# Flamingo block: gated causal cross-attention and ternary-weight quantised feed-forward

A Trainium2 kernel in raw Bass, and a series of changes to it. Each change is traced through the code, then its result is given.

A first `nc.Block()` transposes and splits the attention weights, rounds the feed-forward weights to ternary values and fills the constants. The second block runs one software pipeline on five queues: `walk` visits two sections per pair of sequences, and a section holds projections for the next pair, attention for one sequence, and the output projection, feed-forward and down projection of the three sequences before it. Single buffers such as `v_sb`, `k_blk`, `x_in` and `c_in` are refilled for each pair, and PSUM banks 4 to 7 are shared by several stages. Counting semaphores order the queues against one another: a producer attaches `then_inc` to its last instruction, and `c.tile(back)` and `c.pair(back)` give most of the counts that consumers wait for.

## The inputs

The reference program's inputs, by name, type and shape:

~~~text
x: float32 [128, 128, 256]
ctx_1024: float32 [128, 128, 256]
g_xattn: float32 [1]
g_ffn: float32 [1]
L0_xattn_Wq: float32 [256, 256]
L0_xattn_bq: float32 [256]
L0_xattn_Wk: float32 [256, 256]
L0_xattn_bk: float32 [256]
L0_xattn_Wv: float32 [256, 256]
L0_xattn_bv: float32 [256]
L0_xattn_Wo: float32 [256, 256]
L0_xattn_bo: float32 [256]
L0_ffn_w_gate: float32 [1024, 256]
L0_ffn_w_up: float32 [1024, 256]
L0_ffn_w_down: float32 [256, 1024]
~~~

## The kernel

This version passes the check below.

~~~python
import concourse.bass as bass
from concourse import mybir
from contextlib import ExitStack
F32 = mybir.dt.float32
F32R = mybir.dt.float32r
F16 = mybir.dt.float16
BF16 = mybir.dt.bfloat16
ALU = mybir.AluOpType
ACT = mybir.ActivationFunctionType
AX = mybir.AxisListType
P = 128
BANK = 512
HI, LO = 0, 1
TERMS = ((HI, HI), (LO, HI), (HI, LO))
LN_EPS = 1e-5
QUANT_MIN = 1e-5
QMAX = 127.0
ROUND16 = 1536.0
ROUND32 = 12582912.0
MASKED = -1e30
def flamingo_block(nc, x, ctx_in, g_x, g_f, wq, bq, wk, bk, wv, bv, wo, bo, w_gate, w_up, w_down, out):
    N_SEQ, T, D = x.shape
    INNER = w_gate.shape[0]
    HEADS, HD = 16, D // 16
    DC = D // P
    IC = INNER // P
    HPC = P // HD
    VW = 32
    HALF = INNER // 2
    PAIRS = N_SEQ // 2
    assert T == P and DC == 2 and HALF == BANK and PAIRS > 6
    SCALE = float(HD) ** -0.5
    es = ExitStack()
    with es:
        def sb(name, shape, dt=F32):
            return es.enter_context(nc.sbuf_tensor(name, shape, dt))
        def sem(name):
            return es.enter_context(nc.semaphore(name))
        psum = es.enter_context(nc.psum_tensor("psum", [P, 8 * BANK], F32))
        def bank(b, n=1):
            return psum[:, b * BANK:(b + n) * BANK]
        ident = sb("ident", [P, P])
        ident16 = sb("ident16", [P, P], F16)
        identb = sb("identb", [P, P], BF16)
        ones = sb("ones", [P, P])
        causal = sb("causal", [P, 4 * P], BF16)
        minus_half = sb("minus_half", [P, 1])
        w_nat = sb("w_nat", [P, 4, DC, D])
        w_t = [sb(f"w_t{n}", [P, 2, DC, D], F32R) for n in range(4)]
        wo_f = sb("wo_f", [P, DC, D])
        g_nat = sb("g_nat", [P, 3, 2 * INNER])
        g_tern = sb("g_tern", [P, 3, 2 * INNER], F16)
        wg_t = sb("wg_t", [P, DC, INNER], F16)
        wu_t = sb("wu_t", [P, DC, INNER], F16)
        wd_t = sb("wd_t", [P, IC, D], F16)
        bq_c = sb("bq_c", [P, DC])
        bk_c = sb("bk_c", [P, DC])
        bv_c = sb("bv_c", [P, DC])
        bv_b = sb("bv_b", [P, DC, P])
        bo_b = sb("bo_b", [P, D])
        bo_eff = sb("bo_eff", [P, D])
        gates = sb("gates", [P, 2])
        tgates = sb("tgates", [P, 2])
        wabs = sb("wabs", [P, 3])
        wmean = sb("wmean", [P, 3])
        wscale = sb("wscale", [P, 3])
        cst = sb("cst", [P, 4])
        x_in = sb("x_in", [P, 2, D])
        c_in = sb("c_in", [P, 2, D])
        xb = sb("xb", [P, 2, D])
        x_res = sb("x_res", [P, 2, D])
        xn = sb("xn", [P, 2, D])
        x_f = sb("x_f", [P, DC * 2 * P])
        xn_t = sb("xn_t", [P, 2, DC, 2 * P], F32R)
        c_f = sb("c_f", [P, DC * 2 * P])
        c_t = sb("c_t", [P, 2, DC, 2 * P], F32R)
        q_f = sb("q_f", [P, DC * 2 * P])
        q_t = sb("q_t", [P, 2, DC, 2, P], F32R)
        k_f = sb("k_f", [P, DC * 2 * P])
        k_t = sb("k_t", [P, 2, DC, 2, P], F32R)
        k_blk = sb("k_blk", [P, 2, DC, 2, HPC, P], F32R)
        v_sb = sb("v_sb", [P, 2, HEADS, VW])
        prob = sb("prob", [P, HEADS, P])
        prob_t = sb("prob_t", [P, HEADS, P])
        o_raw = sb("o_raw", [P, 4 * P])
        o_n = sb("o_n", [P, D])
        o_t = sb("o_t", [P, 2, DC, P], F32R)
        row_max = sb("row_max", [P, HEADS])
        row_rcp = sb("row_rcp", [P, HEADS])
        x1 = sb("x1", [P, 2, D])
        xc = sb("xc", [P, D])
        xq = sb("xq", [P, D], F16)
        xq_t = sb("xq_t", [P, DC, P], F16)
        th = sb("th", [P, 2, HALF])
        gu = sb("gu", [P, 2, HALF])
        h = sb("h", [P, 2, HALF])
        hq = sb("hq", [P, INNER], F16)
        h_t = sb("h_t", [P, INNER], F16)
        y = sb("y", [P, 2, D])
        st1 = sb("st1", [P, 2, 6])
        mv1 = sb("mv1", [P, 2, 2])
        ln1 = sb("ln1", [P, 2, 3])
        st2 = sb("st2", [P, 6])
        mv2 = sb("mv2", [P, 2])
        ln2 = sb("ln2", [P, 4])
        sm = sb("sm", [P, 2, 16])
        w_in = [sem(f"w_in{n}") for n in range(4)]
        g_in = [sem(f"g_in{n}") for n in range(3)]
        b_in = sem("b_in")
        made = sem("made")
        w_tr = sem("w_tr")
        w_hi = sem("w_hi")
        w_lo = sem("w_lo")
        tg_done = sem("tg_done")
        bvb_done = sem("bvb_done")
        wof_done = sem("wof_done")
        bo_mm = sem("bo_mm")
        dset = sem("dset")
        abs_done = sem("abs_done")
        abs_mm = sem("abs_mm")
        tern = sem("tern")
        g_tr = sem("g_tr")
        g_ev = sem("g_ev")
        with nc.Block() as block:
            @block.sync
            def _(sp):
                for n, w in enumerate((wq, wk, wv, wo)):
                    sp.dma_start(w_nat[:, n], w.rearrange("(c p) i -> p c i", p=P)).then_inc(w_in[n], 16)
                for n, w in enumerate((w_gate, w_up)):
                    sp.dma_start(g_nat[:, n, :].rearrange("p (c i) -> p c i", i=D),
                                 w.rearrange("(c p) i -> p c i", p=P)).then_inc(g_in[n], 16)
                sp.dma_start(g_nat[:, 2, :].rearrange("p (c i) -> p c i", i=INNER),
                             w_down.rearrange("(c p) i -> p c i", p=P)).then_inc(g_in[2], 16)
            @block.scalar
            def _(act):
                with nc.allow_non_contiguous_dma(reason="a few hundred bias values"):
                    for dst, src in ((bq_c, bq), (bk_c, bk), (bv_c, bv)):
                        act.dma_start(dst[:, :], src.rearrange("(c p) -> p c", p=P)).then_inc(b_in, 16)
                act.dma_start(bo_b[:, :], bo.rearrange("(a d) -> a d", a=1).to_broadcast((P, D))).then_inc(b_in, 16)
                for n, g in enumerate((g_x, g_f)):
                    act.dma_start(gates[:, n:n + 1], g.rearrange("(a d) -> a d", a=1).to_broadcast((P, 1))).then_inc(b_in, 16)
                act.wait_ge(b_in, 6 * 16)
                nc.scalar.activation(tgates[:, :], gates[:, :], ACT.Tanh).then_inc(tg_done, 1)
                act.wait_ge(tg_done, 1)
                for n in range(4):
                    act.wait_ge(w_tr, n + 1)
                    nc.scalar.activation(w_t[n][:, HI].rearrange("p c o -> p (c o)"), bank(n), ACT.Identity,
                                         scale=(SCALE, 1.0, 1.0, tgates[:, 0:1])[n]).then_inc(w_hi, 1)
            @block.gpsimd
            def _(pool):
                nc.gpsimd.memset(ones[:, :], 1.0).then_inc(made, 1)
                nc.gpsimd.memset(causal[:, :], 0.0).then_inc(made, 1)
                pool.wait_ge(made, 2)
                nc.gpsimd.affine_select(out=ident[:, :], in_=ones[:, :], compare_op=ALU.is_equal, fill=0.0, base=0,
                                        pattern=[[1, P]], channel_multiplier=-1).then_inc(made, 1)
                pool.wait_ge(made, 3)
                nc.gpsimd.tensor_copy(ident16[:, :], ident[:, :])
                nc.gpsimd.tensor_copy(identb[:, :], ident[:, :])
                nc.gpsimd.affine_select(out=causal[:, :].rearrange("p (a k) -> p a k", a=4),
                                        in_=causal[:, :].rearrange("p (a k) -> p a k", a=4),
                                        compare_op=ALU.is_ge, fill=MASKED, base=0,
                                        pattern=[[0, 4], [-1, P]], channel_multiplier=1)
                nc.gpsimd.memset(minus_half[:, :], -0.5)
                nc.gpsimd.memset(k_blk[:, :, :, :, :, :].bitcast(F32), 0.0)
                nc.gpsimd.memset(v_sb[:, :, :, HD:VW], 0.0).then_inc(made, 1)
                pool.wait_ge(made, 4)
                nc.gpsimd.memset(v_sb[:, :, :, HD:HD + 1], 1.0).then_inc(made, 1)
            @block.tensor
            def _(pe):
                pe.wait_ge(made, 4)
                for n in range(4):
                    pe.wait_ge(w_in[n], 16)
                    for ic in range(DC):
                        for oc in range(DC):
                            at = n * BANK + ic * D + oc * P
                            last = nc.tensor.transpose(psum[:, at:at + P], w_nat[:, n, oc, ic * P:(ic + 1) * P], ident[:, :])
                    last.then_inc(w_tr, 1)
                pe.wait_ge(bvb_done, 1)
                pe.wait_ge(wof_done, 1)
                for ic in range(DC):
                    last = nc.tensor.matmul(bank(4)[:, 0:D], bv_b[:, ic, :], wo_f[:, ic, :], start=ic == 0, stop=ic == DC - 1)
                last.then_inc(bo_mm, 1)
                pe.wait_ge(abs_done, 3)
                nc.tensor.matmul(bank(5)[:, 0:3], ones[:, :], wabs[:, :], start=True, stop=True).then_inc(abs_mm, 1)
                for n in range(3):
                    pe.wait_ge(tern, n + 1)
                    if n == 1:
                        pe.wait_ge(w_lo, 4)
                        pe.wait_ge(wof_done, 1)
                    b0 = (6, 0, 2)[n]
                    dst = bank(b0, 2).bitcast(F16)
                    for k in range(IC):
                        for c in range(DC):
                            if n < 2:
                                src, at = g_tern[:, n, k * D + c * P:k * D + (c + 1) * P], c * INNER + k * P
                            else:
                                src, at = g_tern[:, n, c * INNER + k * P:c * INNER + (k + 1) * P], k * D + c * P
                            last = nc.tensor.transpose(dst[:, at:at + P], src, ident16[:, :])
                    last.then_inc(g_tr, 1)
            @block.vector
            def _(dve):
                steps = [0]
                def link(ins):
                    steps[0] += 1
                    ins.then_inc(dset, 1)
                    dve.wait_ge(dset, steps[0])
                dve.wait_ge(b_in, 6 * 16)
                link(nc.vector.tensor_scalar(bq_c[:, :], bq_c[:, :], SCALE, None, ALU.mult))
                nc.vector.tensor_copy(bv_b[:, :, :], bv_c[:, :].unsqueeze(2).to_broadcast((P, DC, P))).then_inc(bvb_done, 1)
                for n in range(3):
                    dve.wait_ge(g_in[n], 16)
                    nc.vector.tensor_reduce(out=wabs[:, n:n + 1], in_=g_nat[:, n, :], axis=AX.X, op=ALU.add,
                                            apply_absolute_value=True).then_inc(abs_done, 1)
                for n in range(4):
                    dve.wait_ge(w_hi, n + 1)
                    lo, hi = (w_t[n][:, part].rearrange("p c o -> p (c o)") for part in (LO, HI))
                    nc.vector.scalar_tensor_tensor(out=lo, in0=bank(n), scalar=(SCALE, 1.0, 1.0, tgates[:, 0:1])[n],
                                                   in1=hi.bitcast(F32), op0=ALU.mult, op1=ALU.subtract).then_inc(w_lo, 1)
                nc.vector.tensor_scalar(wo_f[:, :, :].rearrange("p c o -> p (c o)"), bank(3), tgates[:, 0:1], None,
                                        ALU.mult).then_inc(wof_done, 1)
                dve.wait_ge(bo_mm, 1)
                nc.vector.scalar_tensor_tensor(out=bo_eff[:, :], in0=bo_b[:, :], scalar=tgates[:, 0:1],
                                               in1=bank(4)[:, 0:D], op0=ALU.mult, op1=ALU.add)
                dve.wait_ge(abs_mm, 1)
                link(nc.vector.tensor_scalar(wmean[:, :], bank(5)[:, 0:3], 1.0 / (INNER * D), QUANT_MIN, ALU.mult, ALU.max))
                link(nc.vector.reciprocal(wscale[:, :], wmean[:, :]))
                link(nc.vector.tensor_scalar(cst[:, 0:1], wmean[:, 0:1], 0.5 / QMAX, None, ALU.mult))
                link(nc.vector.tensor_scalar(cst[:, 1:2], cst[:, 0:1], wmean[:, 1:2], 1.0 / QMAX, ALU.mult, ALU.mult))
                link(nc.vector.tensor_scalar(cst[:, 2:3], wmean[:, 2:3], tgates[:, 1:2], 1.0 / QMAX, ALU.mult, ALU.mult))
                for n in range(3):
                    v = g_nat[:, n, :]
                    link(nc.vector.tensor_scalar(v, v, wscale[:, n:n + 1], 1.0, ALU.mult, ALU.min))
                    link(nc.vector.tensor_scalar(v, v, -1.0, ROUND32, ALU.max, ALU.add))
                    nc.vector.tensor_scalar(g_tern[:, n, :], v, -ROUND32, None, ALU.add).then_inc(tern, 1)
                for n, dst in enumerate((wg_t, wu_t, wd_t)):
                    dve.wait_ge(g_tr, n + 1)
                    nc.vector.tensor_copy(dst[:, :, :].rearrange("p a b -> p (a b)"),
                                          bank((6, 0, 2)[n], 2).bitcast(F16)).then_inc(g_ev, 1)
                dve.wait_ge(g_ev, 3)
        x_ld, c_ld, kb_ld = sem("x_ld"), sem("c_ld"), sem("kb_ld")
        y_st = [sem("y_st0"), sem("y_st1")]
        ctx_cp, k_cp, xn_cp, q_cp = sem("ctx_cp"), sem("k_cp"), sem("xn_cp"), sem("q_cp")
        res_ok = sem("res_ok")
        ctx_tr, ctx_hi, ctx_lo = sem("ctx_tr"), sem("ctx_hi"), sem("ctx_lo")
        ln1_st = sem("ln1_st")
        ln1_ag = sem("ln1_ag")
        ln1_sm = sem("ln1_sm")
        ln1_rs = sem("ln1_rs")
        xn_ok = sem("xn_ok")
        xn_tr, xn_hi, xn_lo = sem("xn_tr"), sem("xn_hi"), sem("xn_lo")
        k_mm, k_hi, k_lo = sem("k_mm"), sem("k_hi"), sem("k_lo")
        q_mm, q_hi, q_lo = sem("q_mm"), sem("q_hi"), sem("q_lo")
        v_mm, v_ok = sem("v_mm"), sem("v_ok")
        xb_ok = sem("xb_ok")
        s_mm = [sem("s_mm0"), sem("s_mm1")]
        s_max = [sem("s_max0"), sem("s_max1")]
        s_sub = sem("s_sub")
        s_exp = [sem("s_exp0"), sem("s_exp1")]
        p_tr = [sem("p_tr0"), sem("p_tr1")]
        p_ok = [sem("p_ok0"), sem("p_ok1")]
        pv_mm = [sem("pv_mm0"), sem("pv_mm1")]
        o_ok = sem("o_ok")
        on_tr, on_rc, on_ok = sem("on_tr"), sem("on_rc"), sem("on_ok")
        ot_tr, ot_hi, ot_lo = sem("ot_tr"), sem("ot_hi"), sem("ot_lo")
        xo_mm, x1_ok = sem("xo_mm"), sem("x1_ok")
        ln2_st, ln2_ag, ln2_sm, ln2_rs, xc_ok = sem("ln2_st"), sem("ln2_ag"), sem("ln2_sm"), sem("ln2_rs"), sem("xc_ok")
        xs_1, xs_2, xs_3, xs_4 = sem("xs_1"), sem("xs_2"), sem("xs_3"), sem("xs_4")
        xq_ok, xq_tr, xqt_ok = sem("xq_ok"), sem("xq_tr"), sem("xqt_ok")
        gu_mm = [sem("gu_mm0"), sem("gu_mm1")]
        th_ok = [sem("th_ok0"), sem("th_ok1")]
        gu_ok = [sem("gu_ok0"), sem("gu_ok1")]
        h_ok = [sem("h_ok0"), sem("h_ok1")]
        hs_0, hs_1, hs_2, hs_3, hs_4, hs_5 = (sem(f"hs_{n}") for n in range(6))
        hq_ok, h_tr, ht_ok = sem("hq_ok"), sem("h_tr"), sem("ht_ok")
        dn_mm, y_ok = sem("dn_mm"), sem("y_ok")
        S_B = [bank(0, 2), bank(2, 2)]
        GATE, UP = bank(4), bank(5)
        DOWN = bank(7)[:, 0:D]
        XQ16 = bank(4).bitcast(F16)
        T16 = bank(5).bitcast(F16)
        IN_T, B6, B7 = bank(4), bank(6), bank(7)
        OT_PS, XO_PS = bank(6)[:, 0:D], bank(7)[:, D:2 * D]
        X_V = x.rearrange("(n s) t d -> n t s d", s=2)
        C_V = ctx_in.rearrange("(n s) t d -> n t s d", s=2)
        def wait(eng, s, value):
            if not isinstance(value, int) or value > 0:
                eng.wait_ge(s, value)
        held = sem("held")
        def hold(eng):
            eng.sem_inc(held, 1)
        class Section:
            def __init__(self, even, s, proj=True, attn=True, outp=True, ffn=True, down=True, more=True):
                self.even, self.s = even, s
                self.proj, self.attn, self.outp, self.ffn, self.down, self.more = proj, attn, outp, ffn, down, more
            def tile(self, back):
                return self.even + (self.s + 1 - back)
            def pair(self, back):
                return self.even + (4 - 2 * back)
        def sections(even, first=0, last=0):
            n = even if isinstance(even, int) else None
            got = []
            for s in range(2):
                t = None if n is None else n + s
                got.append(Section(
                    even, s,
                    proj=n is None or n // 2 + 1 < PAIRS,
                    attn=t is None or 0 <= t < N_SEQ,
                    outp=t is None or 1 <= t <= N_SEQ,
                    ffn=t is None or 2 <= t < N_SEQ + 2,
                    down=t is None or 3 <= t < N_SEQ + 3,
                    more=n is None or n // 2 + 2 < PAIRS))
            return got
        def walk(eng, body):
            for i in (-1, 0, 1):
                for c in sections(2 * i):
                    body(c)
            with eng.Fori(4, 2 * (PAIRS - 2), 2) as even:
                for c in sections(even):
                    body(c)
            for i in range(PAIRS - 2, PAIRS + 2):
                for c in sections(2 * i):
                    body(c)
        with nc.Block() as block:
            @block.sync
            def _(sp):
                def load_x(c):
                    wait(sp, xn_ok, c.pair(0))
                    hold(sp)
                    wait(sp, xb_ok, c.pair(0))
                    hold(sp)
                    sp.dma_start(x_in[:, :, :], X_V[c.even // 2 + 2]).then_inc(x_ld, 32)
                def load_ctx(c):
                    wait(sp, ctx_tr, c.pair(0))
                    hold(sp)
                    sp.dma_start(c_in[:, :, :], C_V[c.even // 2 + 2]).then_inc(c_ld, 32)
                def spread_k(c):
                    wait(sp, k_hi, c.pair(0))
                    hold(sp)
                    wait(sp, k_lo, c.pair(0))
                    hold(sp)
                    wait(sp, s_mm[1], c.even + 2)
                    hold(sp)
                    for g in range(HPC):
                        rows = slice(HD * g, HD * (g + 1))
                        sp.dma_start(k_blk[rows, :, :, :, g, :].rearrange("p a c s k -> p (a c s) k").bitcast(F32),
                                     k_t[rows, :, :, :, :].rearrange("p a c s k -> p (a c s) k").bitcast(F32)).then_inc(kb_ld, 16)
                def store(c):
                    wait(sp, y_ok, c.tile(3))
                    hold(sp)
                    tile = c.even + (c.s - 3)
                    sp.dma_start(out[tile], y[:, 1 - c.s, :]).then_inc(y_st[1 - c.s], 32)
                def body(c):
                    if c.s == 0 and c.more:
                        load_ctx(c)
                    if c.s == 1 and c.proj:
                        spread_k(c)
                    if c.down:
                        store(c)
                    if c.s == 1 and c.more:
                        load_x(c)
                sp.dma_start(x_in[:, :, :], X_V[0]).then_inc(x_ld, 32)
                sp.dma_start(c_in[:, :, :], C_V[0]).then_inc(c_ld, 32)
                walk(sp, body)
                for s in range(2):
                    sp.wait_ge(y_st[s], 32 * PAIRS)
            @block.tensor
            def _(pe):
                def scores(c, half):
                    if half == 0:
                        pe.wait_ge(q_hi, c.even + 2)
                        pe.wait_ge(q_lo, c.even + 2)
                        pe.wait_ge(kb_ld, c.even * (8 * HPC) + 16 * HPC)
                    wait(pe, p_ok[half], c.tile(1))
                    for b in range(2):
                        dst = S_B[half][:, b * BANK:(b + 1) * BANK]
                        for n, (a, w) in enumerate(TERMS):
                            nc.tensor.matmul(dst, q_t[:, a, half, c.s, :],
                                             k_blk[:, w, half, c.s, 4 * b:4 * b + 4, :],
                                             start=n == 0, stop=False)
                        last = nc.tensor.matmul(dst, identb[:, :], causal[:, :], start=False, stop=True)
                    last.then_inc(s_mm[half], 1)
                def probs_t(c, half):
                    pe.wait_ge(s_exp[half], c.tile(0))
                    for n in range(HPC):
                        last = nc.tensor.transpose(S_B[half][:, n * P:(n + 1) * P], prob[:, HPC * half + n, :], ident[:, :])
                    last.then_inc(p_tr[half], 1)
                def values(c, half):
                    if half == 0:
                        pe.wait_ge(v_ok, c.even + 2)
                        if c.proj:
                            pe.wait_ge(k_cp if c.s == 0 else q_cp, c.pair(0))
                    pe.wait_ge(p_ok[half], c.tile(0))
                    for n in range(HPC * half, HPC * (half + 1)):
                        g, j = n // 4, n % 4
                        last = nc.tensor.matmul(B6[VW * j:VW * (j + 1), g * P:(g + 1) * P], v_sb[:, c.s, n, :],
                                                prob_t[:, n, :], start=True, stop=True)
                    last.then_inc(pv_mm[half], 1)
                def out_natural(c):
                    pe.wait_ge(o_ok, c.tile(1))
                    for g in range(4):
                        last = nc.tensor.transpose(B6[:, g * P:(g + 1) * P], o_raw[:, g * P:(g + 1) * P], ident[:, :])
                    last.then_inc(on_tr, 1)
                def out_t(c):
                    pe.wait_ge(on_ok, c.tile(1))
                    for ic in range(DC):
                        last = nc.tensor.transpose(OT_PS[:, ic * P:(ic + 1) * P], o_n[:, ic * P:(ic + 1) * P], ident[:, :])
                    last.then_inc(ot_tr, 1)
                def out_proj(c):
                    pe.wait_ge(ot_hi, c.tile(1))
                    pe.wait_ge(ot_lo, c.tile(1))
                    wait(pe, y_ok, c.tile(3))
                    n = 0
                    for ic in range(DC):
                        for a, w in TERMS:
                            last = nc.tensor.matmul(XO_PS, o_t[:, a, ic, :], w_t[3][:, w, ic, :],
                                                    start=n == 0, stop=n == 3 * DC - 1)
                            n += 1
                    last.then_inc(xo_mm, 1)
                def inputs_t(c):
                    if c.s == 0:
                        pe.wait_ge(c_ld, c.even * 16 + 64)
                        src, done = c_in, ctx_tr
                    else:
                        pe.wait_ge(xn_ok, c.pair(0))
                        src, done = xn, xn_tr
                    if c.ffn:
                        pe.wait_ge(xqt_ok, c.tile(2))
                    for ic in range(DC):
                        for s in range(2):
                            at = ic * 2 * P + s * P
                            last = nc.tensor.transpose(IN_T[:, at:at + P], src[:, s, ic * P:(ic + 1) * P], ident[:, :])
                    last.then_inc(done, 2)
                def project_qk(c):
                    src, n_w, done = (c_t, 1, k_mm) if c.s == 0 else (xn_t, 0, q_mm)
                    for s_ in (ctx_hi, ctx_lo) if c.s == 0 else (xn_hi, xn_lo):
                        pe.wait_ge(s_, c.pair(0))
                    if c.outp:
                        pe.wait_ge(ot_lo, c.tile(1))
                    for oc in range(DC):
                        n = 0
                        for ic in range(DC):
                            for a, w in TERMS:
                                last = nc.tensor.matmul(B6[:, oc * 2 * P:(oc + 1) * 2 * P],
                                                        w_t[n_w][:, w, ic, oc * P:(oc + 1) * P], src[:, a, ic, :],
                                                        start=n == 0, stop=n == 3 * DC - 1)
                                n += 1
                    last.then_inc(done, 2)
                def project_v(c):
                    if c.outp:
                        pe.wait_ge(x1_ok, c.tile(1))
                    for s in range(2):
                        n = 0
                        for ic in range(DC):
                            for a, w in TERMS:
                                last = nc.tensor.matmul(B7[:, s * D:(s + 1) * D], c_t[:, a, ic, s * P:(s + 1) * P],
                                                        w_t[2][:, w, ic, :], start=n == 0, stop=n == 3 * DC - 1)
                                n += 1
                    last.then_inc(v_mm, 2)
                def gate_up(c, half):
                    if half == 0:
                        pe.wait_ge(xqt_ok, c.tile(2))
                        wait(pe, ht_ok, c.tile(3))
                        if c.proj:
                            pe.wait_ge(ctx_cp if c.s == 0 else xn_cp, c.pair(0))
                    else:
                        pe.wait_ge(h_ok[0], c.tile(2))
                    for dst, w in ((GATE, wg_t), (UP, wu_t)):
                        for ic in range(DC):
                            last = nc.tensor.matmul(dst, xq_t[:, ic, :], w[:, ic, half * HALF:(half + 1) * HALF],
                                                    start=ic == 0, stop=ic == DC - 1)
                    last.then_inc(gu_mm[half], 1)
                def hidden_t(c):
                    pe.wait_ge(hq_ok, c.tile(3))
                    for k in range(IC):
                        last = nc.tensor.transpose(T16[:, k * P:(k + 1) * P], hq[:, k * P:(k + 1) * P], ident16[:, :])
                    last.then_inc(h_tr, 1)
                def down(c):
                    pe.wait_ge(ht_ok, c.tile(3))
                    if c.s == 0 and c.attn:
                        pe.wait_ge(v_ok, c.even + 2)
                    elif c.s == 1:
                        pe.wait_ge(x1_ok, c.tile(2))
                    for k in range(IC):
                        last = nc.tensor.matmul(DOWN, h_t[:, k * P:(k + 1) * P], wd_t[:, k, :], start=k == 0, stop=k == IC - 1)
                    last.then_inc(dn_mm, 1)
                def quant_t(c):
                    pe.wait_ge(xq_ok, c.tile(2))
                    wait(pe, h_ok[1], c.tile(3))
                    for ic in range(DC):
                        last = nc.tensor.transpose(XQ16[:, ic * P:(ic + 1) * P], xq[:, ic * P:(ic + 1) * P], ident16[:, :])
                    last.then_inc(xq_tr, 1)
                def body(c):
                    if c.attn:
                        scores(c, 0)
                    if c.ffn:
                        quant_t(c)
                    if c.outp:
                        out_natural(c)
                    if c.down:
                        hidden_t(c)
                    if c.attn:
                        scores(c, 1)
                    if c.proj:
                        inputs_t(c)
                    if c.outp:
                        out_t(c)
                    if c.attn:
                        probs_t(c, 0)
                    if c.down:
                        down(c)
                    if c.ffn:
                        gate_up(c, 0)
                    if c.outp:
                        out_proj(c)
                    if c.proj:
                        project_qk(c)
                    if c.ffn:
                        gate_up(c, 1)
                    if c.attn:
                        values(c, 0)
                        probs_t(c, 1)
                    if c.proj and c.s == 1:
                        project_v(c)
                    if c.attn:
                        values(c, 1)
                walk(pe, body)
            @block.scalar
            def _(act):
                def exp(c):
                    act.wait_ge(s_sub, c.tile(0))
                    v = prob[:, 0:HPC, :]
                    nc.scalar.activation(v, v, ACT.Exp).then_inc(s_exp[0], 1)
                def exp_heads(c):
                    act.wait_ge(s_max[1], c.tile(0))
                    wait(act, p_tr[1], c.tile(1))
                    for n in range(HPC):
                        last = nc.scalar.activation(prob[:, HPC + n, :], S_B[1][:, n * P:(n + 1) * P], ACT.Exp,
                                                    bias=row_max[:, HPC + n:HPC + n + 1])
                    last.then_inc(s_exp[1], 1)
                def probs_out(c, half):
                    act.wait_ge(p_tr[half], c.tile(0))
                    wait(act, pv_mm[half], c.tile(1))
                    nc.scalar.copy(prob_t[:, HPC * half:HPC * (half + 1), :].rearrange("p h k -> p (h k)"),
                                   S_B[half]).then_inc(p_ok[half], 1)
                def tanh(c, half):
                    act.wait_ge(gu_mm[half], c.tile(2))
                    if half == 0:
                        act.wait_ge(xs_4, c.tile(2))
                    wait(act, gu_ok[half], c.tile(3))
                    nc.scalar.activation(th[:, half, :], GATE, ACT.Tanh, scale=sm[:, c.s, 4:5]).then_inc(th_ok[half], 1)
                def out_t(c):
                    act.wait_ge(ot_tr, c.tile(1))
                    nc.scalar.copy(o_t[:, HI].rearrange("p c q -> p (c q)"), OT_PS).then_inc(ot_hi, 1)
                def inputs_t(c):
                    read, dst, free, done = (ctx_tr, c_f, ctx_lo, ctx_cp) if c.s == 0 else (xn_tr, x_f, xn_lo, xn_cp)
                    act.wait_ge(read, c.pair(0))
                    wait(act, free, c.pair(1))
                    nc.scalar.copy(dst[:, :], IN_T).then_inc(done, 2)
                def project_qk(c):
                    read, dst, bias, free, done = (k_mm, k_f, bk_c, k_lo, k_cp) if c.s == 0 else (q_mm, q_f, bq_c, q_lo, q_cp)
                    act.wait_ge(read, c.pair(0))
                    wait(act, free, c.pair(1))
                    for oc in range(DC):
                        cols = slice(oc * 2 * P, (oc + 1) * 2 * P)
                        nc.scalar.activation(dst[:, cols], B6[:, cols], ACT.Identity, bias=bias[:, oc:oc + 1]).then_inc(done, 1)
                def keep_residual(c):
                    act.wait_ge(xb_ok, c.even + (2 if c.s == 0 else 3))
                    wait(act, x1_ok, c.tile(1))
                    nc.scalar.copy(x_res[:, 1 - c.s, :], xb[:, 1 - c.s, :]).then_inc(res_ok, 1)
                def hidden_t(c):
                    act.wait_ge(h_tr, c.tile(3))
                    nc.scalar.activation(h_t[:, :], T16, ACT.Copy, bias=-ROUND16).then_inc(ht_ok, 1)
                def values(c):
                    act.wait_ge(pv_mm[1], c.tile(0))
                    wait(act, on_tr, c.tile(1))
                    nc.scalar.copy(o_raw[:, :], B6).then_inc(o_ok, 1)
                def project_v(c):
                    act.wait_ge(v_mm, c.pair(0))
                    wait(act, pv_mm[1], c.tile(0))
                    nc.scalar.copy(v_sb[:, :, :, 0:HD].rearrange("p s h d -> p (s h) d"),
                                   B7.rearrange("p (a d) -> p a d", d=HD)).then_inc(v_ok, 2)
                def quant_t(c):
                    act.wait_ge(xq_tr, c.tile(2))
                    nc.scalar.activation(xq_t[:, :, :].rearrange("p c t -> p (c t)"), XQ16[:, 0:D], ACT.Copy,
                                         bias=-ROUND16).then_inc(xqt_ok, 1)
                def body(c):
                    if c.ffn:
                        quant_t(c)
                    if c.down:
                        hidden_t(c)
                    if c.attn:
                        exp(c)
                    if c.proj:
                        inputs_t(c)
                    if c.outp:
                        out_t(c)
                    if c.attn:
                        exp_heads(c)
                    if c.ffn:
                        tanh(c, 0)
                    if c.attn:
                        probs_out(c, 0)
                    if c.proj:
                        project_qk(c)
                    if c.ffn:
                        tanh(c, 1)
                    if c.attn:
                        probs_out(c, 1)
                    if (c.s == 0 and c.attn) or (c.s == 1 and c.proj):
                        keep_residual(c)
                    if c.attn:
                        values(c)
                    if c.proj and c.s == 1:
                        project_v(c)
                walk(act, body)
            @block.vector
            def _(dve):
                def top(c, half):
                    dve.wait_ge(s_mm[half], c.tile(0))
                    if half == 1:
                        wait(dve, s_exp[1], c.tile(1))
                    nc.vector.tensor_reduce(out=row_max[:, HPC * half:HPC * (half + 1)],
                                            in_=S_B[half].rearrange("p (h k) -> p h k", k=P), axis=AX.X,
                                            op=ALU.max, negate=True).then_inc(s_max[half], 1)
                def shift(c):
                    dve.wait_ge(s_max[0], c.tile(0))
                    wait(dve, p_tr[0], c.tile(1))
                    nc.vector.tensor_tensor(prob[:, 0:HPC, :], S_B[0].rearrange("p (h k) -> p h k", k=P),
                                            row_max[:, 0:HPC].unsqueeze(2).to_broadcast((P, HPC, P)), ALU.add).then_inc(s_sub, 1)
                def out_natural(c):
                    dve.wait_ge(on_tr, c.tile(1))
                    on = B6.rearrange("p (h w) -> p h w", w=VW)
                    nc.vector.reciprocal(row_rcp[:, :], on[:, :, HD]).then_inc(on_rc, 1)
                    dve.wait_ge(on_rc, c.tile(1))
                    wait(dve, ot_tr, c.tile(2))
                    nc.vector.tensor_tensor(o_n[:, :].rearrange("p (h d) -> p h d", d=HD), on[:, :, 0:HD],
                                            row_rcp[:, :].unsqueeze(2).to_broadcast((P, HEADS, HD)), ALU.mult).then_inc(on_ok, 1)
                def gated(c, half):
                    dve.wait_ge(th_ok[half], c.tile(2))
                    wait(dve, h_ok[half], c.tile(3))
                    nc.vector.scalar_tensor_tensor(out=gu[:, half, :], in0=th[:, half, :], scalar=1.0, in1=UP,
                                                   op0=ALU.add, op1=ALU.mult).then_inc(gu_ok[half], 1)
                    dve.wait_ge(gu_ok[half], c.tile(2))
                    wait(dve, hq_ok, c.tile(3))
                    nc.vector.tensor_tensor(h[:, half, :], gu[:, half, :], GATE, ALU.mult).then_inc(h_ok[half], 1)
                def out_t(c):
                    dve.wait_ge(ot_hi, c.tile(1))
                    nc.vector.tensor_tensor(o_t[:, LO].rearrange("p c q -> p (c q)"), OT_PS,
                                            o_t[:, HI].rearrange("p c q -> p (c q)").bitcast(F32), ALU.subtract).then_inc(ot_lo, 1)
                def residual(c):
                    t = 1 - c.s
                    dve.wait_ge(xo_mm, c.tile(1))
                    dve.wait_ge(res_ok, c.tile(1))
                    wait(dve, y_ok, c.tile(3))
                    nc.vector.tensor_tensor(x1[:, t, :], XO_PS, x_res[:, t, :], ALU.add).then_inc(x1_ok, 1)
                    dve.wait_ge(x1_ok, c.tile(1))
                    nc.vector.bn_stats(out=st2[:, :], in_=x1[:, t, :]).then_inc(ln2_st, 1)
                    dve.wait_ge(ln2_st, c.tile(1))
                    hold(dve)
                    nc.vector.bn_aggr(out=mv2[:, :], in_=st2[:, :]).then_inc(ln2_ag, 1)
                    dve.wait_ge(ln2_ag, c.tile(1))
                    wait(dve, xc_ok, c.tile(2))
                    nc.vector.tensor_scalar(ln2[:, 1:2], mv2[:, 1:2], LN_EPS, None, ALU.add)
                    nc.vector.tensor_scalar(ln2[:, 0:1], mv2[:, 0:1], -1.0, None, ALU.mult).then_inc(ln2_sm, 1)
                def row_scales(c):
                    t = 1 - c.s
                    dve.wait_ge(xc_ok, c.tile(1))
                    dve.wait_ge(ln2_rs, c.tile(1))
                    nc.vector.tensor_reduce(out=sm[:, t, 0:1], in_=xc[:, :], axis=AX.X, op=ALU.max,
                                            apply_absolute_value=True).then_inc(xs_1, 1)
                    dve.wait_ge(xs_1, c.tile(1))
                    nc.vector.tensor_scalar(sm[:, t, 1:2], sm[:, t, 0:1], ln2[:, 2:3], QUANT_MIN, ALU.mult, ALU.max).then_inc(xs_2, 1)
                    dve.wait_ge(xs_2, c.tile(1))
                    nc.vector.reciprocal(sm[:, t, 2:3], sm[:, t, 1:2]).then_inc(xs_3, 1)
                    dve.wait_ge(xs_3, c.tile(1))
                    nc.vector.tensor_scalar(sm[:, t, 4:5], sm[:, t, 1:2], cst[:, 0:1], None, ALU.mult)
                    nc.vector.tensor_scalar(sm[:, t, 3:4], sm[:, t, 2:3], ln2[:, 2:3], QMAX, ALU.mult, ALU.mult).then_inc(xs_4, 1)
                def hidden_scales(c):
                    t = c.s
                    nc.vector.tensor_scalar(sm[:, t, 5:6], sm[:, t, 1:2], sm[:, t, 1:2], cst[:, 1:2], ALU.mult, ALU.mult).then_inc(hs_0, 1)
                    dve.wait_ge(h_ok[1], c.tile(2))
                    nc.vector.tensor_reduce(out=sm[:, t, 6:7], in_=h[:, :, :].rearrange("p a b -> p (a b)"), axis=AX.X, op=ALU.max,
                                            apply_absolute_value=True).then_inc(hs_1, 1)
                    dve.wait_ge(hs_0, c.tile(2))
                    dve.wait_ge(hs_1, c.tile(2))
                    nc.vector.tensor_scalar(sm[:, t, 7:8], sm[:, t, 6:7], sm[:, t, 5:6], QUANT_MIN, ALU.mult, ALU.max).then_inc(hs_2, 1)
                    dve.wait_ge(hs_2, c.tile(2))
                    nc.vector.reciprocal(sm[:, t, 8:9], sm[:, t, 7:8]).then_inc(hs_3, 1)
                    dve.wait_ge(hs_3, c.tile(2))
                    nc.vector.tensor_scalar(sm[:, t, 10:11], sm[:, t, 7:8], cst[:, 2:3], None, ALU.mult).then_inc(hs_5, 1)
                    nc.vector.tensor_scalar(sm[:, t, 9:10], sm[:, t, 8:9], sm[:, t, 5:6], QMAX, ALU.mult, ALU.mult).then_inc(hs_4, 1)
                def result(c):
                    t = 1 - c.s
                    dve.wait_ge(dn_mm, c.tile(3))
                    dve.wait_ge(hs_5, c.tile(3))
                    wait(dve, y_st[t], c.even * 16 + (32 * c.s - 64))
                    nc.vector.scalar_tensor_tensor(out=y[:, t, :], in0=DOWN, scalar=sm[:, t, 10:11], in1=x1[:, t, :],
                                                   op0=ALU.mult, op1=ALU.add).then_inc(y_ok, 1)
                def first_norm(c):
                    dve.wait_ge(x_ld, c.even * 16 + 64)
                    wait(dve, xn_ok, c.pair(1))
                    for s in range(2):
                        nc.vector.bn_stats(out=st1[:, s, :], in_=x_in[:, s, :]).then_inc(ln1_st, 1)
                    dve.wait_ge(ln1_st, c.pair(0))
                    hold(dve)
                    for s in range(2):
                        nc.vector.bn_aggr(out=mv1[:, s, :], in_=st1[:, s, :]).then_inc(ln1_ag, 1)
                    dve.wait_ge(ln1_ag, c.pair(0))
                    nc.vector.tensor_scalar(ln1[:, :, 0], mv1[:, :, 0], -1.0, None, ALU.mult)
                    nc.vector.tensor_scalar(ln1[:, :, 1], mv1[:, :, 1], LN_EPS, None, ALU.add).then_inc(ln1_sm, 2)
                def body(c):
                    if c.attn:
                        top(c, 0)
                        shift(c)
                    if c.outp:
                        out_natural(c)
                    if c.attn:
                        top(c, 1)
                    if c.outp:
                        out_t(c)
                    if c.down:
                        result(c)
                    if c.proj and c.s == 0:
                        first_norm(c)
                    if c.ffn:
                        gated(c, 0)
                    if c.outp:
                        residual(c)
                    if c.ffn:
                        gated(c, 1)
                    if c.outp:
                        row_scales(c)
                    if c.ffn:
                        hidden_scales(c)
                walk(dve, body)
            @block.gpsimd
            def _(pool):
                def add_bias(c):
                    pool.wait_ge(x_ld, c.even * 16 + 64)
                    wait(pool, res_ok, c.even + 2)
                    for s in range(2):
                        nc.gpsimd.tensor_tensor(xb[:, s, :], x_in[:, s, :], bo_eff[:, :], ALU.add).then_inc(xb_ok, 1)
                def first_norm(c):
                    pool.wait_ge(ln1_sm, c.pair(0))
                    for s in range(2):
                        nc.gpsimd.tensor_tensor(ln1[:, s, 2:3], ln1[:, s, 1:2], minus_half[:, :], ALU.pow).then_inc(ln1_rs, 1)
                    pool.wait_ge(ln1_rs, c.pair(0))
                    wait(pool, xn_tr, c.pair(1))
                    hold(pool)
                    for s in range(2):
                        nc.gpsimd.tensor_scalar(xn[:, s, :], x_in[:, s, :], ln1[:, s, 0:1], ln1[:, s, 2:3],
                                                ALU.add, ALU.mult).then_inc(xn_ok, 1)
                def centre(c):
                    t = 1 - c.s
                    pool.wait_ge(ln2_sm, c.tile(1))
                    wait(pool, xs_4, c.tile(2))
                    hold(pool)
                    nc.gpsimd.tensor_scalar(xc[:, :], x1[:, t, :], ln2[:, 0:1], 1.0, ALU.add, ALU.mult).then_inc(xc_ok, 1)
                    nc.gpsimd.tensor_tensor(ln2[:, 2:3], ln2[:, 1:2], minus_half[:, :], ALU.pow).then_inc(ln2_rs, 1)
                def quantise(c):
                    t = 1 - c.s
                    pool.wait_ge(xs_4, c.tile(1))
                    wait(pool, xq_tr, c.tile(2))
                    hold(pool)
                    nc.gpsimd.tensor_scalar(xq[:, :], xc[:, :], sm[:, t, 3:4], ROUND16, ALU.mult, ALU.add).then_inc(xq_ok, 1)
                def quantise_hidden(c):
                    pool.wait_ge(hs_4, c.tile(2))
                    wait(pool, h_tr, c.tile(3))
                    hold(pool)
                    nc.gpsimd.tensor_scalar(hq[:, :], h[:, :, :].rearrange("p a b -> p (a b)"), sm[:, c.s, 9:10], ROUND16,
                                            ALU.mult, ALU.add).then_inc(hq_ok, 1)
                def split(whole, parts, hi_ok, lo_ok, c):
                    hi, lo = parts
                    nc.gpsimd.tensor_scalar(hi, whole, 1.0, 0.0, ALU.mult, ALU.add).then_inc(hi_ok, 2)
                    pool.wait_ge(hi_ok, c.pair(0))
                    nc.gpsimd.tensor_tensor(lo, whole, hi.bitcast(F32), ALU.subtract).then_inc(lo_ok, 2)
                def split_inputs(c):
                    if c.s == 0:
                        pool.wait_ge(ctx_cp, c.pair(0))
                        wait(pool, v_mm, c.pair(1))
                        whole, dst, hi_ok, lo_ok = c_f, c_t, ctx_hi, ctx_lo
                    else:
                        pool.wait_ge(xn_cp, c.pair(0))
                        whole, dst, hi_ok, lo_ok = x_f, xn_t, xn_hi, xn_lo
                    hold(pool)
                    split(whole[:, :], [dst[:, n].rearrange("p c q -> p (c q)") for n in (HI, LO)], hi_ok, lo_ok, c)
                def split_qk(c):
                    if c.s == 0:
                        pool.wait_ge(k_cp, c.pair(0))
                        wait(pool, kb_ld, c.even * (8 * HPC) + 16 * HPC)
                        whole, dst, hi_ok, lo_ok = k_f, k_t, k_hi, k_lo
                    else:
                        pool.wait_ge(q_cp, c.pair(0))
                        whole, dst, hi_ok, lo_ok = q_f, q_t, q_hi, q_lo
                    hold(pool)
                    split(whole[:, :], [dst[:, n].rearrange("p c s q -> p (c s q)") for n in (HI, LO)], hi_ok, lo_ok, c)
                def body(c):
                    if c.proj:
                        split_inputs(c)
                    if c.proj and c.s == 0:
                        first_norm(c)
                    if c.proj and c.s == 1:
                        add_bias(c)
                    if c.outp:
                        centre(c)
                    if c.proj:
                        split_qk(c)
                    if c.outp:
                        quantise(c)
                    if c.ffn:
                        quantise_hidden(c)
                walk(pool, body)
_INS = ['x', 'ctx_1024', 'g_xattn', 'g_ffn', 'L0_xattn_Wq', 'L0_xattn_bq', 'L0_xattn_Wk', 'L0_xattn_bk', 'L0_xattn_Wv',
        'L0_xattn_bv', 'L0_xattn_Wo', 'L0_xattn_bo', 'L0_ffn_w_gate', 'L0_ffn_w_up', 'L0_ffn_w_down']
def kernel(**inputs):
    import numpy as np
    import concourse.bacc as bacc
    from concourse.bass_utils import run_bass_kernel_spmd as run
    nc = bacc.Bacc("TRN2", target_bir_lowering=False, num_devices=1)
    arrays, args = {}, []
    for name in _INS:
        a = np.ascontiguousarray(inputs[name])
        arrays[f"in_{name}"] = a
        args.append(nc.dram_tensor(f"in_{name}", a.shape, mybir.dt.from_np(a.dtype), kind="ExternalInput").ap())
    out = nc.dram_tensor("out", inputs["x"].shape, F32, kind="ExternalOutput").ap()
    flamingo_block(nc, *args, out)
    r = run(nc, [arrays], core_ids=[0])
    return r.results[0]["out"]
~~~

## The check

Each version is built for the chip and then run in the instruction-level simulator with its race detector on. The run must end, and the outputs must be finite and agree with the reference within bounds. A version can fail by a data race (a PSUM bank conflict among them), a semaphore race, a deadlock, NaN or inf, wrong values, a read of memory that it has not written, or a refusal by the build. The simulator fills memory that was never written with NaN and refuses most reads of bytes that still belong to an earlier tile.

## Change 1, to the kernel above

~~~diff
--- before.py
+++ after.py
@@ -325,28 +325,21 @@
             def _(sp):
                 def load_x(c):
                     wait(sp, xn_ok, c.pair(0))
-                    hold(sp)
                     wait(sp, xb_ok, c.pair(0))
-                    hold(sp)
                     sp.dma_start(x_in[:, :, :], X_V[c.even // 2 + 2]).then_inc(x_ld, 32)
                 def load_ctx(c):
                     wait(sp, ctx_tr, c.pair(0))
-                    hold(sp)
                     sp.dma_start(c_in[:, :, :], C_V[c.even // 2 + 2]).then_inc(c_ld, 32)
                 def spread_k(c):
                     wait(sp, k_hi, c.pair(0))
-                    hold(sp)
                     wait(sp, k_lo, c.pair(0))
-                    hold(sp)
                     wait(sp, s_mm[1], c.even + 2)
-                    hold(sp)
                     for g in range(HPC):
                         rows = slice(HD * g, HD * (g + 1))
                         sp.dma_start(k_blk[rows, :, :, :, g, :].rearrange("p a c s k -> p (a c s) k").bitcast(F32),
                                      k_t[rows, :, :, :, :].rearrange("p a c s k -> p (a c s) k").bitcast(F32)).then_inc(kb_ld, 16)
                 def store(c):
                     wait(sp, y_ok, c.tile(3))
-                    hold(sp)
                     tile = c.even + (c.s - 3)
                     sp.dma_start(out[tile], y[:, 1 - c.s, :]).then_inc(y_st[1 - c.s], 32)
                 def body(c):
@@ -576,7 +569,6 @@
                     nc.scalar.copy(o_raw[:, :], B6).then_inc(o_ok, 1)
                 def project_v(c):
                     act.wait_ge(v_mm, c.pair(0))
-                    wait(act, pv_mm[1], c.tile(0))
                     nc.scalar.copy(v_sb[:, :, :, 0:HD].rearrange("p s h d -> p (s h) d"),
                                    B7.rearrange("p (a d) -> p a d", d=HD)).then_inc(v_ok, 2)
                 def quant_t(c):
@@ -608,10 +600,10 @@
                         probs_out(c, 1)
                     if (c.s == 0 and c.attn) or (c.s == 1 and c.proj):
                         keep_residual(c)
-                    if c.attn:
-                        values(c)
                     if c.proj and c.s == 1:
                         project_v(c)
+                    if c.attn:
+                        values(c)
                 walk(act, body)
             @block.vector
             def _(dve):
~~~

The change drops every hold from the sync queue, drops project_v's wait on pv_mm[1], and puts project_v ahead of values in the scalar engine's body. Two things are to be checked: whether each sync dma_start still issues only after all the waits written before it, and whether values(c, 1) on the tensor engine has finished reading v_sb before project_v overwrites it.

`hold` is `eng.sem_inc(held, 1)`, an increment that keeps nothing back by itself. In `spread_k` the waits on `k_hi`, `k_lo` and `s_mm[1]` still stand ahead of the eight `sp.dma_start` calls, and `load_x`, `load_ctx` and `store` keep theirs. The Trainium skill, page "DMA: Bandwidth & Descriptors", states that a semaphore wait is served on the issuing sequencer before dispatch, so every DMA still issues after its waits.

Take the section with `c.even` 0 and `c.s` 1. The tensor body ends with `values(c, 0)`, `probs_t(c, 1)`, `project_v(c)`, `values(c, 1)`. The last matmul of `project_v` brings `v_mm` to 4. The matmuls of `values(c, 1)`, which read `v_sb[:, c.s, n, :]` for heads 8 to 15, are issued after it.

The scalar `project_v` now waits only for `v_mm` at 4, and `act.wait_ge(pv_mm[1], c.tile(0))` inside `values` comes later in its queue. The copy into `v_sb[:, :, :, 0:HD]` can therefore overwrite those heads while `values(c, 1)` has yet to read them, which is a data race on `v_sb`.

Verdict: it fails with a data race.

Result: the version failed with a data race.

~~~text
RaceCondition: Single-core race (core 0)
WRITE(v_sb) without proper synchronization with prior op READ(v_sb) which is PE instruction #256, but this WRITE is only synchronized with PE instructions through #255.
Prior Instruction I-611 :  PE Matmult wait:S[p_ok1]>=2 out=[dt.float32@psum_set+3328:[[4096, 32], [1, 128]]] in=[dt.float32@prob_t_set+1024:[[2048, 128], [1, 128]], dt.float32@v_sb_set+768:[[1024, 128], [1, 32]]] start_tensor_calc=True stop_tensor_calc=True tile_size=(128, 32) tile_position=(0, 0) 
Current Instruction I-1846 : ACT TensorCopy out=[dt.float32@v_sb_set:[[1024, 128], [32, 32], [1, 16]]] in=[dt.float32@psum_set+3584:[[4096, 128], [1, 512]]]  update:S[v_ok]+=2
~~~

## Change 2, to the kernel above

~~~diff
--- before.py
+++ after.py
@@ -325,7 +325,6 @@
             def _(sp):
                 def load_x(c):
                     wait(sp, xn_ok, c.pair(0))
-                    hold(sp)
                     wait(sp, xb_ok, c.pair(0))
                     hold(sp)
                     sp.dma_start(x_in[:, :, :], X_V[c.even // 2 + 2]).then_inc(x_ld, 32)
@@ -335,9 +334,7 @@
                     sp.dma_start(c_in[:, :, :], C_V[c.even // 2 + 2]).then_inc(c_ld, 32)
                 def spread_k(c):
                     wait(sp, k_hi, c.pair(0))
-                    hold(sp)
                     wait(sp, k_lo, c.pair(0))
-                    hold(sp)
                     wait(sp, s_mm[1], c.even + 2)
                     hold(sp)
                     for g in range(HPC):
@@ -576,7 +573,6 @@
                     nc.scalar.copy(o_raw[:, :], B6).then_inc(o_ok, 1)
                 def project_v(c):
                     act.wait_ge(v_mm, c.pair(0))
-                    wait(act, pv_mm[1], c.tile(0))
                     nc.scalar.copy(v_sb[:, :, :, 0:HD].rearrange("p s h d -> p (s h) d"),
                                    B7.rearrange("p (a d) -> p a d", d=HD)).then_inc(v_ok, 2)
                 def quant_t(c):
@@ -608,10 +604,10 @@
                         probs_out(c, 1)
                     if (c.s == 0 and c.attn) or (c.s == 1 and c.proj):
                         keep_residual(c)
-                    if c.attn:
-                        values(c)
                     if c.proj and c.s == 1:
                         project_v(c)
+                    if c.attn:
+                        values(c)
                 walk(act, body)
             @block.vector
             def _(dve):
~~~

The change drops the holds between consecutive waits in load_x and spread_k, drops project_v's wait on pv_mm[1], and places project_v before values on the scalar engine. Two things are to be checked: whether every matmul of values(c, 1) has read v_sb before project_v's copy writes it, and whether the DMAs of load_x and spread_k still wait for every semaphore listed ahead of them.

On the tensor engine a section with `c.s` 1 issues `project_v(c)` and then `values(c, 1)`. The first raises `v_mm` by 2 on its last matmul. The second reads `v_sb[:, c.s, n, :]` for heads 8 to 15 and raises `pv_mm[1]` on its last matmul. With `c.even` 0 the scalar `project_v` waits for `v_mm` at `c.pair(0)`, which is 4.

The Trainium skill, page "TensorE: Matmul & The Clock Gate", states that matmuls start and complete in program order. `v_mm` at 4 thus covers `values(c, 0)` but none of `values(c, 1)`, which may still be waiting for `p_ok[1]` at 2. The first scalar wait on `pv_mm[1]` at 2 is now the one in `values`, behind `project_v`. The copy into `v_sb[:, :, :, 0:HD]` writes both sequences' heads with nothing ordering it after those reads: a data race on `v_sb`.

`load_x` keeps its waits on `xn_ok` and `xb_ok`, and `spread_k` those on `k_hi`, `k_lo` and `s_mm[1]`. Each is served on the sync sequencer before the DMA is dispatched, so both helpers stay ordered.

Verdict: it fails with a data race.

Result: the version failed with a data race.

~~~text
RaceCondition: Single-core race (core 0)
WRITE(v_sb) without proper synchronization with prior op READ(v_sb) which is PE instruction #256, but this WRITE is only synchronized with PE instructions through #255.
Prior Instruction I-634 :  PE Matmult wait:S[p_ok1]>=2 out=[dt.float32@psum_set+3328:[[4096, 32], [1, 128]]] in=[dt.float32@prob_t_set+1024:[[2048, 128], [1, 128]], dt.float32@v_sb_set+768:[[1024, 128], [1, 32]]] start_tensor_calc=True stop_tensor_calc=True tile_size=(128, 32) tile_position=(0, 0) 
Current Instruction I-1869 : ACT TensorCopy out=[dt.float32@v_sb_set:[[1024, 128], [32, 32], [1, 16]]] in=[dt.float32@psum_set+3584:[[4096, 128], [1, 512]]]  update:S[v_ok]+=2
~~~

## Change 3, to the kernel above

~~~diff
--- before.py
+++ after.py
@@ -325,28 +325,21 @@
             def _(sp):
                 def load_x(c):
                     wait(sp, xn_ok, c.pair(0))
-                    hold(sp)
                     wait(sp, xb_ok, c.pair(0))
-                    hold(sp)
                     sp.dma_start(x_in[:, :, :], X_V[c.even // 2 + 2]).then_inc(x_ld, 32)
                 def load_ctx(c):
                     wait(sp, ctx_tr, c.pair(0))
-                    hold(sp)
                     sp.dma_start(c_in[:, :, :], C_V[c.even // 2 + 2]).then_inc(c_ld, 32)
                 def spread_k(c):
                     wait(sp, k_hi, c.pair(0))
-                    hold(sp)
                     wait(sp, k_lo, c.pair(0))
-                    hold(sp)
                     wait(sp, s_mm[1], c.even + 2)
-                    hold(sp)
                     for g in range(HPC):
                         rows = slice(HD * g, HD * (g + 1))
                         sp.dma_start(k_blk[rows, :, :, :, g, :].rearrange("p a c s k -> p (a c s) k").bitcast(F32),
                                      k_t[rows, :, :, :, :].rearrange("p a c s k -> p (a c s) k").bitcast(F32)).then_inc(kb_ld, 16)
                 def store(c):
                     wait(sp, y_ok, c.tile(3))
-                    hold(sp)
                     tile = c.even + (c.s - 3)
                     sp.dma_start(out[tile], y[:, 1 - c.s, :]).then_inc(y_st[1 - c.s], 32)
                 def body(c):
@@ -576,7 +569,6 @@
                     nc.scalar.copy(o_raw[:, :], B6).then_inc(o_ok, 1)
                 def project_v(c):
                     act.wait_ge(v_mm, c.pair(0))
-                    wait(act, pv_mm[1], c.tile(0))
                     nc.scalar.copy(v_sb[:, :, :, 0:HD].rearrange("p s h d -> p (s h) d"),
                                    B7.rearrange("p (a d) -> p a d", d=HD)).then_inc(v_ok, 2)
                 def quant_t(c):
~~~

The change removes every hold from the sync queue and project_v's wait on pv_mm[1], leaving the scalar engine's order of values and project_v as it was. Two things are to be checked: whether the wait inside the scalar values orders project_v's write of v_sb after the tensor engine's last read, and whether each sync dma_start still issues only after its own waits.

The scalar body calls `values(c)` and then, where `c.proj and c.s == 1`, `project_v(c)`. `values` carries `act.wait_ge(pv_mm[1], c.tile(0))`, a count of `c.even + 2` when `c.s` is 1. `pv_mm[1]` rises by 1 on the last matmul of each `values(c, 1)`, so that count covers sequence `c.even + 1`. Matmuls complete in program order, hence every read of `v_sb` for both sequences is over by then.

The Trainium skill, page "PSUM — Partial Sum Buffer", states that the ScalarE queue is strict FIFO, so the copy in `project_v` starts behind that wait. In the section with `c.even` -2, `values` is not called, but `c.tile(0)` is 0 there, the removed `wait` emitted nothing, and no matmul has yet been issued that reads `v_sb`.

On the sync queue `load_ctx` keeps `ctx_tr`, `load_x` keeps `xn_ok` and `xb_ok`, `spread_k` keeps `k_hi`, `k_lo` and `s_mm[1]`, and `store` keeps `y_ok`. The sequencer serves these waits before it dispatches the DMA; the removed `sem_inc(held, 1)` was only an increment.

Verdict: it passes the check.

Result: the version passed the check.

## Change 4, to the kernel above

~~~diff
--- before.py
+++ after.py
@@ -325,7 +325,6 @@
             def _(sp):
                 def load_x(c):
                     wait(sp, xn_ok, c.pair(0))
-                    hold(sp)
                     wait(sp, xb_ok, c.pair(0))
                     hold(sp)
                     sp.dma_start(x_in[:, :, :], X_V[c.even // 2 + 2]).then_inc(x_ld, 32)
@@ -335,9 +334,7 @@
                     sp.dma_start(c_in[:, :, :], C_V[c.even // 2 + 2]).then_inc(c_ld, 32)
                 def spread_k(c):
                     wait(sp, k_hi, c.pair(0))
-                    hold(sp)
                     wait(sp, k_lo, c.pair(0))
-                    hold(sp)
                     wait(sp, s_mm[1], c.even + 2)
                     hold(sp)
                     for g in range(HPC):
@@ -576,7 +573,6 @@
                     nc.scalar.copy(o_raw[:, :], B6).then_inc(o_ok, 1)
                 def project_v(c):
                     act.wait_ge(v_mm, c.pair(0))
-                    wait(act, pv_mm[1], c.tile(0))
                     nc.scalar.copy(v_sb[:, :, :, 0:HD].rearrange("p s h d -> p (s h) d"),
                                    B7.rearrange("p (a d) -> p a d", d=HD)).then_inc(v_ok, 2)
                 def quant_t(c):
~~~

The change removes the holds that stand between waits in load_x and spread_k, keeps those directly before the DMAs, and removes project_v's wait on pv_mm[1]. Two things are to be checked: whether consecutive waits in load_x and spread_k all take effect before the DMA, and whether project_v's write of v_sb still comes after values(c, 1) has read it.

`load_x` now has `wait(sp, xn_ok, c.pair(0))` directly followed by `wait(sp, xb_ok, c.pair(0))`. Both semaphores rise by 2 per pair, so at `c.even` -2 each must reach 2, one for each `s` of the loop that reads `x_in`. `spread_k` lists `k_hi`, `k_lo` and `s_mm[1]` at `c.even + 2`; the last shows that `scores(c, 1)` of both sequences has read `k_blk`. The sync sequencer serves every wait ahead of a DMA before dispatching it, and the dropped `sem_inc(held, 1)` between two waits released neither of them.

The scalar order is `values(c)`, then `project_v(c)` in sections with `c.s` 1. `values` waits for `pv_mm[1]` at `c.tile(0)`, which is `c.even + 2`, raised by the last of the eight matmuls of `values(c, 1)`. The scalar queue is strict FIFO, so the copy into `v_sb[:, :, :, 0:HD]` follows that wait and, as matmuls complete in program order, every earlier read of `v_sb`. At `c.even` -2 the count is 0: the deleted `wait` emitted nothing, and attention has not yet read `v_sb`.

Verdict: it passes the check.

Result: the version passed the check.
